# A change to a kernel

A Trainium2 kernel in Tile. Each change is traced through the code before it is run; then its result is given, and at the end why.

## The inputs

From the reference program:

~~~python
kernel_name = 'mk_adj_resnorm_d2_adj_128_4f014b'
~~~

The reference program's inputs, by name, type and shape:

~~~text
x: float32 [16, 1024, 128]
adj: float32 [16, 1024, 1024]
nodemask: float32 [16, 1024]
L0_gnn_weight: float32 [4, 128, 128]
L0_gnn_w_ih: float32 [4, 384, 128]
L0_gnn_w_hh: float32 [4, 384, 128]
L0_gnn_b_ih: float32 [4, 384]
L0_gnn_b_hh: float32 [4, 384]
L1_gnn_Wr1: float32 [128, 128]
L1_gnn_Wx1: float32 [128, 128]
L1_gnn_b1: float32 [128]
L1_gnn_g1: float32 [128]
L1_gnn_be1: float32 [128]
L1_gnn_Wr2: float32 [128, 128]
L1_gnn_Wx2: float32 [128, 128]
L1_gnn_b2: float32 [128]
L1_gnn_g2: float32 [128]
L1_gnn_be2: float32 [128]
L1_gnn_Wr3: float32 [128, 128]
L1_gnn_Wx3: float32 [128, 128]
L1_gnn_b3: float32 [128]
L1_gnn_g3: float32 [128]
L1_gnn_be3: float32 [128]
L1_gnn_Wl: float32 [384, 128]
L1_gnn_bl: float32 [128]
~~~

## The kernel

This version passes the check below. Parts that the changes do not touch are left out, as marked.

~~~python
from contextlib import ExitStack
import concourse.bass as bass
import concourse.tile as tile
from concourse import mybir
from concourse.masks import make_identity
# ... lines 6 to 15 stand in the diff
B = 16
N = 1024
C = 128
NB = N // P
HF = 512
L0 = 4
ROW = 141
# ... lines 23 to 28 stand in the diff
    return bass.AP(tensor=ap_row.tensor, offset=ap_row.offset, ap=[[0, P], [1, n]])
class Dilate:
    def __init__(self, ctx, tc, cst, adj, not_r):
        self.tc, self.nc, self.cst, self.adj, self.not_r = tc, tc.nc, cst, adj, not_r
        nc = self.nc
        pool = lambda name, **k: ctx.enter_context(tc.tile_pool(name=name, **k))
        self.one = pool("d_one", bufs=1)
        self.two = pool("d_two", bufs=2)
        self.small = pool("d_small", bufs=3)
        self.dram = pool("d_dram", bufs=1, space=DRAM)
        self.ps = pool("d_ps", bufs=1, space=PSUM)
        self.removed = [self.dram.tile([N, N], BF, name=f"rt{b}") for b in range(B)]
        self.coef = self.one.tile([B, ROW], F32, name="coef")
        nc.vector.memset(self.coef, 1.0)
        nc.vector.memset(self.coef[:, TAIL + 1:TAIL + 2], -1.0)
        nc.vector.memset(self.coef[:, TAIL + 2:TAIL + 3], -0.5)
        nc.vector.memset(self.coef[:, TAIL + 5:TAIL + 6], 2.0)
        self.stage = self.one.tile([P, B, ROW], BF, name="stage")
        for i, v in ((1, -8.5), (2, 1.0), (3, MAGIC), (4, -MAGIC), (5, 0.0)):
            nc.vector.memset(self.stage[:, :, TAIL + i:TAIL + i + 1], v)
        self.counts = self.one.tile([P, B, NB], F32, name="counts")
        self.free = {}
    def load(self, k, b):
        nc, n0 = self.nc, k * P
        a = self.two.tile([P, N], F32, name="d_a")
        nc.sync.dma_start(a, self.adj[b, n0:n0 + P, :])
        ns = self.one.tile([P, N], U8, name=f"ns{b}")
        self.free[b] = ns
        nc.gpsimd.tensor_scalar(ns[:, n0:], a[:, n0:], 0.0, None, op0=ALU.is_le)
        if k:
            rt = self.two.tile([P, N], BF, name="d_rt")
            nc.sync.dma_start(rt[:, :n0], self.removed[b][n0:n0 + P, :n0])
            nc.vector.scalar_tensor_tensor(ns[:, :n0], a[:, :n0], 0.0, rt[:, :n0],
                                           op0=ALU.is_le, op1=ALU.max)
        nc.vector.tensor_reduce(self.counts[:, b, :], ns.rearrange("p (k j) -> p k j", k=NB),
                                axis=AX.X, op=ALU.add)
        nc.gpsimd.tensor_scalar(self.stage[:, b, k:k + P], ns[:, n0:n0 + P], -1.0, 1.0,
                                op0=ALU.mult, op1=ALU.add)
    def start_chain(self, k):
        nc, st = self.nc, self.stage
# ... lines 69 to 80 left out
    def chain_step(self, k, t):
# ... lines 82 to 93 left out
        lo, hi = k + t + 1, k + P
# ... lines 95 to 103 left out
        col = S[:, t + 1:, k + t]
        nc.vector.scalar_tensor_tensor(col, r[:, :m], 0.0, col, op0=ALU.is_equal, op1=ALU.mult)
    def end_chain(self, k):
        nc = self.nc
        pt = self.ps.tile([P, 4, B], F32, name="d_tr")
        for i in range(4):
            nc.tensor.transpose(pt[:, i, :], self.par[:, :, i], self.cst["ident"][:B, :B])
# ... lines 111 to 119 left out
    def rank(self, k, b):
        nc, n0, row, ns = self.nc, k * P, self.row, self.free[b]
# ... lines 122 to 128 left out
        nc.scalar.activation(x, rk, AF.Identity, bias=row[:, 4, b:b + 1], scale=row[:, 0, b:b + 1])
        nc.scalar.activation(y, rk, AF.Identity, bias=row[:, 5, b:b + 1])
        nc.gpsimd.tensor_tensor(x, x, y, ALU.mult)
        return x
    def remove(self, k, b, x):
        nc, n0, row, ns = self.nc, k * P, self.row, self.free[b]
        nr = self.two.tile([P, N], BF, name="d_nr")
# ... lines 136 to 138 left out
        if later:
            pt = self.ps.tile([P, NB - 1, P], BF, name="d_tr")
            for i in range(later):
                c0 = n0 + (i + 1) * P
                nc.tensor.transpose(pt[:, i, :], nr[:, c0:c0 + P], self.cst["ident_b"])
            rt = self.two.tile([P, NB - 1, P], BF, name="d_rt2")
            nc.scalar.activation(rt[:, :later, :], pt[:, :later, :], AF.Copy, bias=1.0, scale=-1.0)
            nc.sync.dma_start(rows_of(self.removed[b][n0 + P:, n0:n0 + P]), rt[:, :later, :])
    def steps(self):
        for b in range(B):
            self.load(0, b)
            yield 3.0
        for k in range(NB):
            self.start_chain(k)
            for t in range(P):
                self.chain_step(k, t)
                yield 1.9
            self.end_chain(k)
            x = {}
            for i in range(B + 3):
                if i < B:
                    x[i] = self.rank(k, i)
                if 1 <= i <= B:
                    self.remove(k, i - 1, x.pop(i - 1))
                if i >= 3 and k + 1 < NB:
                    self.load(k + 1, i - 3)
                yield 5.0
class Gru:
    def __init__(self, ctx, tc, cst, x, adj, weight, w_ih, w_hh, b_ih, b_hh, summed):
        self.tc, self.nc, self.cst = tc, tc.nc, cst
        self.x, self.adj, self.summed = x, adj, summed
        nc = self.nc
        pool = lambda name, **k: ctx.enter_context(tc.tile_pool(name=name, **k))
# ... lines 172 to 177 stand in the diff
        nc.sync.dma_start(self.w, weight.rearrange("l c d -> c l d"))
        self.wi = self.one.tile([C, L0, 3, C], F32, name="gwi")
        self.wh = self.one.tile([C, L0, 3, C], F32, name="gwh")
        for src, dst in ((w_ih, self.wi), (w_hh, self.wh)):
            for l in range(L0):
                t = self.wk.tile([C, 3, C], F32, name="g_w_in")
                nc.sync.dma_start(t, src[l].rearrange("(g p) c -> p g c", p=C))
                pt = self.ps2.tile([P, 4, P], F32, name="g_hw")
                for g in range(3):
                    nc.tensor.transpose(pt[:, g, :], t[:, g, :], cst["ident"])
                nc.vector.tensor_copy(dst[:, l], pt[:, :3, :])
        self.bi = self.one.tile([C, L0 * 3], F32, name="gbi")
        self.bh = self.one.tile([C, L0 * 3], F32, name="gbh")
        for src, dst in ((b_ih, self.bi), (b_hh, self.bh)):
            t = self.wk.tile([L0 * 3, C], F32, name="g_b_in")
            nc.sync.dma_start(t, src.rearrange("l (g c) -> (l g) c", c=C))
            pt = self.ps2.tile([P, 4, P], F32, name="g_hw")
            nc.tensor.transpose(pt[:, 0, :L0 * 3], t, cst["ident"][:L0 * 3, :L0 * 3])
            nc.vector.tensor_copy(dst, pt[:, 0, :L0 * 3])
        self.bs = self.one.tile([C, L0 * 3], F32, name="gbs")
        nc.vector.tensor_add(self.bs, self.bi, self.bh)
    def load_x(self, b):
        xr = self.one.tile([P, NB, C], F32, name="g_x")
        self.nc.sync.dma_start(xr, rows_of(self.x[b]))
        return xr
    def load_adj(self, b, j):
        a = self.adjp.tile([P, N], F32, name="g_a")
        self.nc.sync.dma_start(a, self.adj[b, j * P:(j + 1) * P, :])
        return a
    def steps(self):
        nc, cst = self.nc, self.cst
        nxt = [self.load_adj(0, j) for j in range(NB)]
        for b in range(B):
            xr, adj = self.load_x(b), nxt
            nxt = []
            h = []
            for f in range(2):
                pt = self.ps2.tile([P, 4, P], F32, name="g_hw")
                for i in range(4):
                    nc.tensor.transpose(pt[:, i, :], xr[:, 4 * f + i, :], cst["ident"])
                ht = self.wk.tile([C, HF], F32, name="g_h", bufs=5)
                nc.scalar.copy(ht, pt.rearrange("p a b -> p (a b)"))
                h.append(ht)
            yield 3.0
            for l in range(L0):
                hw = []
                for f in range(2):
                    pt = self.ps2.tile([P, 4, C], F32, name="g_hw")
                    for i in range(4):
                        nc.tensor.matmul(pt[:, i, :], h[f][:, i * P:(i + 1) * P], self.w[:, l, :],
                                         start=True, stop=True)
                    ht = self.wk.tile([P, 4, C], F32, name="g_hws", bufs=3)
                    nc.scalar.copy(ht, pt)
                    hw.append(ht)
                yield 2.0
# ... lines 233 to 239 stand in the diff
                                         start=(j == 0), stop=(j == NB - 1))
                        if last:
                            nxt.append(self.load_adj(b + 1, j))
                    m = self.wk.tile([C, HF], F32, name="g_ms")
                    nc.scalar.copy(m, pm)
                    yield 7.0
                    gate = []
                    for g in range(2):
                        pg = self.ps3.tile([C, HF], F32, name="g_g")
                        nc.tensor.matmul(pg, self.wh[:, l, g, :], h[f], start=True, stop=False)
                        nc.tensor.matmul(pg, self.wi[:, l, g, :], m, start=False, stop=True)
                        s = self.wk.tile([C, HF], F32, name=f"g_s{g}")
                        nc.scalar.activation(s, pg, AF.Sigmoid, bias=self.bs[:, 3 * l + g:3 * l + g + 1])
                        gate.append(s)
                    r, z = gate
                    ph = self.ps3.tile([C, HF], F32, name="g_g")
                    nc.tensor.matmul(ph, self.wh[:, l, 2, :], h[f], start=True, stop=True)
                    px = self.ps3.tile([C, HF], F32, name="g_g")
                    nc.tensor.matmul(px, self.wi[:, l, 2, :], m, start=True, stop=True)
                    nc.vector.scalar_tensor_tensor(r, ph, self.bh[:, 3 * l + 2:3 * l + 3], r,
                                                   op0=ALU.add, op1=ALU.mult)
                    nc.vector.tensor_add(r, px, r)
                    nc.scalar.activation(r, r, AF.Tanh, bias=self.bi[:, 3 * l + 2:3 * l + 3])
                    hn = self.wk.tile([C, HF], F32, name="g_h", bufs=5)
                    nc.gpsimd.tensor_tensor(hn, h[f], r, ALU.subtract)
# ... lines 265 to 269 left out
            for f in range(2):
                pt = self.ps2.tile([P, 4, P], F32, name="g_hw")
                for i in range(4):
                    nc.tensor.transpose(pt[:, i, :], h[f][:, i * P:(i + 1) * P], cst["ident"])
                for i in range(4):
                    k = 4 * f + i
                    nc.vector.scalar_tensor_tensor(xr[:, k, :], pt[:, i, :], cst["mask"][:, k, b:b + 1],
                                                   xr[:, k, :], op0=ALU.mult, op1=ALU.add)
            nc.sync.dma_start(rows_of(self.summed[b]), xr)
            yield 3.0
def interleave(streams):
    live = [[g, total, 0.0] for g, total in streams]
    while live:
        s = min(live, key=lambda s: s[2] / s[1])
        try:
            s[2] += next(s[0])
        except StopIteration:
            live.remove(s)
class Norm:
    def __init__(self, nc, pool, eps):
        self.nc, self.pool, self.eps = nc, pool, eps
    def __call__(self, out, rows):
        nc = self.nc
        st = self.pool.tile([P, NB, 6], F32, name="ln_st")
        mv = self.pool.tile([P, NB, 2], F32, name="ln_mv")
        for k in range(NB):
            nc.vector.bn_stats(st[:, k, :], rows[:, k, :])
        for k in range(NB):
            nc.vector.bn_aggr(mv[:, k, :], st[:, k, :])
        rs = self.pool.tile([P, NB], F32, name="ln_rs")
        nc.scalar.activation(rs, mv[:, :, 1], AF.Sqrt, bias=self.eps)
        nc.vector.reciprocal(rs, rs)
# ... lines 302 to 308 stand in the diff
    one = pool("s_one", bufs=1)
    keep = pool("s_keep", bufs=1)
    wk = pool("s_wk", bufs=2)
    dram = pool("s_dram", bufs=1, space=DRAM)
    ps2 = pool("s_ps2", bufs=2, space=PSUM)
    wr = one.tile([C, 3, C], F32, name="wr")
    wx = one.tile([C, 3, C], F32, name="wx")
    wl = one.tile([C, 3, C], F32, name="wl")
    for i in range(3):
        nc.sync.dma_start(wr[:, i, :], W[2 * i])
        nc.sync.dma_start(wx[:, i, :], W[2 * i + 1])
    nc.sync.dma_start(wl, Wl.rearrange("(k c) e -> c k e", c=C))
    blb = one.tile([P, C], F32, name="blb")
    nc.sync.dma_start(blb, bcast_row(bl, C))
    vr = one.tile([9, C], F32, name="vr")
    for i, v in enumerate(vec):
        nc.sync.dma_start(vr[i:i + 1, :], v.rearrange("(o c) -> o c", o=1))
    vt = one.tile([C, 9], F32, name="vt")
    pv = ps2.tile([P, 4, P], F32, name="s_tr")
    nc.tensor.transpose(pv[:, 0, :9], vr, ident[:9, :9])
    nc.vector.tensor_copy(vt, pv[:, 0, :9])
    ones = one.tile([P, P], F32, name="ones")
    nc.vector.memset(ones, 1.0)
    eps = one.tile([P, 1], F32, name="eps")
# ... lines 333 to 338 left out
    def transposed(src, n, evac):
        pt = ps2.tile([P, 4, P], F32, name="s_tr")
        for i in range(4):
            nc.tensor.transpose(pt[:, i, :], src(i), ident)
        dst = wk.tile([P, 4, P], F32, name=n, bufs=3)
        evac(dst, pt)
        return dst
    def sage(l, b, rows, ht, at, rd, mf, stats, psa, pso):
# ... lines 347 to 352 left out
        for f in range(2):
# ... lines 354 to 361 left out
            bias = vt[:, 3 * l:3 * l + 1]
# ... lines 363 to 397 left out
    with ExitStack() as c1:
        atp = pool("a_at", c1, bufs=3)
        nrp = pool("a_nr", c1, bufs=3)
        ld = pool("a_ld", c1, bufs=2)
        pse = pool("a_pse", c1, bufs=2, space=PSUM)
        psa = pool("a_psa", c1, bufs=1, space=PSUM)
        pso = pool("a_pso", c1, bufs=2, space=PSUM)
        stats = one.tile([C, 2 * B, 6], F32, name="bn_st0")
        for b in range(B):
            s = ld.tile([P, NB, C], F32, name="a_s")
            nc.sync.dma_start(s, rows_of(summed[b]))
            nr = []
            for f in range(2):
                t = nrp.tile([P, 4, N], BF, name="a_nr")
                nc.sync.dma_start(t, rows_of(not_r[b][f * HF:(f + 1) * HF, :]))
                nr.append(t)
            norm(s, s)
            nc.sync.dma_start(rows_of(x1[b]), s)
            ht = [transposed(lambda i: s[:, 4 * f + i, :], "s_t4",
                             lambda d, p: nc.scalar.copy(d, p)).rearrange("p a b -> p (a b)")
                  for f in range(2)]
            rows = [s[:, 4 * f:4 * f + 4, :] for f in range(2)]
            at4 = [atp.tile([P, 4, N], F32, name="a_at") for _ in range(2)]
            at = [at4[j // 4][:, j % 4, :] for j in range(NB)]
# ... lines 422 to 427 stand in the diff
                    for i in range(4):
                        j = 4 * f + i
                        nc.tensor.transpose(pe[:, i, :], a[:, j * P:(j + 1) * P], ident)
                    nc.vector.tensor_mul(at4[f][:, :, k * P:(k + 1) * P], pe,
                                         nr[f][:, :, k * P:(k + 1) * P])
            rd = wk.tile([P, N], F32, name="s_rd", bufs=1)
            for f in range(2):
                pd = pso.tile([P, HF], F32, name="s_o")
                for j in range(NB):
                    nc.tensor.matmul(pd, ones, at[j][:, f * HF:(f + 1) * HF],
                                     start=(j == 0), stop=(j == NB - 1))
                nc.vector.tensor_scalar(rd[:, f * HF:(f + 1) * HF], pd, 1.0, None, op0=ALU.max)
            nc.vector.reciprocal(rd, rd)
            nc.sync.dma_start(rdeg[b], rd[0:1, :])
            for f in range(2):
                nc.sync.dma_start(adj_t[b][4 * f:4 * f + 4].rearrange("k p n -> p k n"), at4[f])
            mf = row_tile("s_mf", mask[b])
            sage(0, b, rows, ht, at, rd, mf, stats, psa, pso)
        affine = batch_norm(0, stats)
    acc_pool = pool("s_acc", bufs=1)
    acc = [None] * B
    def project(l, b, ht, pp):
        for f in range(2):
            po = pp.tile([C, HF], F32, name="s_p")
# ... lines 452 to 458 left out
    with ExitStack() as c2:
# ... lines 460 to 463 left out
        for l in (1, 2):
            stats = one.tile([C, 2 * B, 6], F32, name=f"bn_st{l}")
            for b in range(B):
# ... lines 467 to 471 left out
                rd = row_tile("s_rd", rdeg[b])
                mf = row_tile("s_mf", mask[b])
                ht = normed(b)
                rows = [transposed(lambda i: ht[f][:, i * P:(i + 1) * P], "s_t4",
# ... lines 476 to 479 left out
    with ExitStack() as c3:
        ld = pool("c_ld", c3, bufs=2)
        psp = pool("c_psp", c3, bufs=2, space=PSUM)
        for b in range(B):
            s = ld.tile([P, NB, C], F32, name="c_x")
            nc.sync.dma_start(s, rows_of(x1[b]))
            ht = normed(b)
            project(2, b, ht, psp)
            for f in range(2):
                pt = ps2.tile([P, 4, P], F32, name="s_tr")
                for i in range(4):
                    nc.tensor.transpose(pt[:, i, :], acc[b][f][:, i * P:(i + 1) * P], ident)
                for i in range(4):
                    k = 4 * f + i
                    m = cst["mask"][:, k, b:b + 1]
                    y = wk.tile([P, C], F32, name="c_y")
                    nc.vector.scalar_tensor_tensor(y, pt[:, i, :], m, blb, op0=ALU.mult, op1=ALU.add)
                    nc.vector.scalar_tensor_tensor(s[:, k, :], y, m, s[:, k, :],
                                                   op0=ALU.mult, op1=ALU.add)
            norm(s, s)
            nc.sync.dma_start(rows_of(out[b]), s)
def make_consts(tc, one, wk, ps, nodemask):
    nc = tc.nc
    ident = one.tile([P, P], F32, name="ident")
    make_identity(nc, ident)
    ident_b = one.tile([P, P], BF, name="ident_b")
    nc.vector.tensor_copy(ident_b, ident)
    one_col = one.tile([P, 1], BF, name="one_col")
    nc.vector.memset(one_col, 1.0)
    nm = wk.tile([B, N], F32, name="nm_in")
    nc.sync.dma_start(nm, nodemask)
    pm = ps.tile([P, NB, B], F32, name="nm_ps")
    for k in range(NB):
        nc.tensor.transpose(pm[:, k, :], nm[:, k * P:(k + 1) * P], ident[:B, :B])
    mask = one.tile([P, NB, B], F32, name="mask")
    nc.vector.tensor_copy(mask, pm)
    t = wk.tile([P, NB, B], F32, name="nm_t")
    nc.vector.tensor_scalar(t, mask, 0.0, 4106.0, op0=ALU.is_equal, op1=ALU.mult)
# ... lines 518 to 536 stand in the diff
        with ExitStack() as c:
            gru = Gru(c, tc, cst, x, adj, weight, w_ih, w_hh, b_ih, b_hh, summed)
            dil = Dilate(c, tc, cst, adj, not_r)
            c.enter_context(tc.manual_schedule(engines={mybir.EngineType.DVE}))
# ... lines 541 to 546 stand in the diff
        + ["L1_gnn_Wl", "L1_gnn_bl"])
def kernel(**inputs):
    import numpy as _np
    import concourse.bacc as _bacc
    from concourse.bass_utils import run_bass_kernel_spmd as _run
    nc = _bacc.Bacc("TRN2", target_bir_lowering=False, num_devices=1)
    arrays, ap = {}, {}
    for name in _INS:
        a = _np.ascontiguousarray(inputs[name])
        arrays[f"in_{name}_dram"] = a
        ap[name] = nc.dram_tensor(f"in_{name}_dram", a.shape, mybir.dt.from_np(a.dtype),
                                  kind="ExternalInput").ap()
    out = nc.dram_tensor("out_0_dram", (B, N, C), F32, kind="ExternalOutput").ap()
    with tile.TileContext(nc) as tc:
        kernel_body(
            tc, ap["x"], ap["adj"], ap["nodemask"],
            *[ap[f"L0_gnn_{n}"] for n in ("weight", "w_ih", "w_hh", "b_ih", "b_hh")],
            W=[ap[f"L1_gnn_{n}{i}"] for i in (1, 2, 3) for n in ("Wr", "Wx")],
            vec=[ap[f"L1_gnn_{n}{i}"] for i in (1, 2, 3) for n in ("b", "g", "be")],
            Wl=ap["L1_gnn_Wl"], bl=ap["L1_gnn_bl"], out=out)
    r = _run(nc, [arrays], core_ids=[0])
    return r.results[0]["out_0_dram"]
~~~

## The check

Each version is built for the chip and then run in the instruction-level simulator with its race detector on. The run must end, and the outputs must be finite and agree with the reference within bounds. A version can fail by a data race, a semaphore race, a deadlock, NaN or inf, wrong values, a read of memory that it has not written, or a refusal by the build. The simulator fills memory that was never written with NaN and refuses most reads of bytes that still belong to an earlier tile. Tile gives a tile its slot at its first write; tiles of one tag take their slots in the order in which the code first writes them, while other ready work may be reordered; a deadlock over slots is found when the kernel is built.

## Change 1, to the kernel above

~~~diff
--- before.py
+++ after.py
@@ -6,10 +6,14 @@
 from concourse._compat import with_exitstack
 F32 = mybir.dt.float32
 BF = mybir.dt.bfloat16
+F16 = mybir.dt.float16
+FR = mybir.dt.float32r
+I32 = mybir.dt.int32
 U8 = mybir.dt.uint8
 AF = mybir.ActivationFunctionType
 ALU = mybir.AluOpType
 AX = mybir.AxisListType
+ET = mybir.EngineType
 PSUM = bass.MemoryType.PSUM
 DRAM = bass.MemoryType.DRAM
 P = 128
@@ -23,6 +27,7 @@
 TAIL = 135
 RKW = 144
 MAGIC = 8388608.0
+HALVES = 4194304.0
 def rows_of(ap):
     return ap.rearrange("(k p) c -> p k c", p=P)
 def bcast_row(ap_row, n):
@@ -172,6 +177,7 @@
         self.one = pool("g_one", bufs=1)
         self.adjp = pool("g_adj", bufs=10)
         self.wk = pool("g_wk", bufs=2)
+        self.ps1 = pool("g_ps1", bufs=1, space=PSUM)
         self.ps2 = pool("g_ps2", bufs=2, space=PSUM)
         self.ps3 = pool("g_ps3", bufs=3, space=PSUM)
         self.w = self.one.tile([C, L0, C], F32, name="gw")
@@ -233,7 +239,7 @@
                 new = []
                 for f in range(2):
                     cols = slice(f * HF, (f + 1) * HF)
-                    pm = self.ps2.tile([C, HF], F32, name="g_m")
+                    pm = self.ps1.tile([C, HF], F32, name="g_m")
                     last = l == L0 - 1 and f == 1 and b + 1 < B
                     for j in range(NB):
                         nc.tensor.matmul(pm, hw[j // 4][:, j % 4, :], adj[j][:, cols],
@@ -302,7 +308,7 @@
         for k in range(NB):
             nc.vector.tensor_scalar(out[:, k, :], rows[:, k, :], mv[:, k, 0:1], rs[:, k:k + 1],
                                     op0=ALU.subtract, op1=ALU.mult)
-def sage_layers(ctx, tc, cst, adj, mask, not_r, summed, x1, W, vec, Wl, bl, out):
+def sage_layers(ctx, tc, cst, adj, mask, not_r, summed, x1, W, vec, Wl, bl, out, bad=None):
     nc = tc.nc
     ident = cst["ident"]
     pool = lambda name, c=ctx, **k: c.enter_context(tc.tile_pool(name=name, **k))
@@ -422,6 +428,11 @@
             for k in range(NB):
                 a = ld.tile([P, N], F32, name="a_a")
                 nc.sync.dma_start(a, adj[b, k * P:(k + 1) * P, :])
+                if bad is not None:
+                    junk = ld.tile([P, N], F16, name="a_junk", bufs=1)
+                    c = B // FixPoint.G * NB + b * NB + k
+                    nc.vector.scalar_tensor_tensor(junk, a, 0.0, a, op0=ALU.is_gt, op1=ALU.not_equal,
+                                                   accum_out=bad[:, c:c + 1])
                 nc.vector.scalar_tensor_tensor(a, a, 0.0, nr[k // 4][:, k % 4, :], op0=ALU.max, op1=ALU.mult)
                 for f in range(2):
                     pe = pse.tile([P, 4, P], F32, name="a_pe")
@@ -518,19 +529,417 @@
     first = one.tile([P, NB, B], BF, name="first")
     nc.vector.tensor_scalar(first, t, -10.0, None, op0=ALU.add)
     return {"ident": ident, "ident_b": ident_b, "one_col": one_col, "mask": mask, "first": first}
-@with_exitstack
-def kernel_body(ctx: ExitStack, tc: tile.TileContext, x, adj, nodemask,
-                            weight, w_ih, w_hh, b_ih, b_hh, W, vec, Wl, bl, out):
+class FixPoint:
+    G = 4
+    LOTS = 6
+    def __init__(self, ctx, tc, cst, adj, not_r, bad):
+        self.tc, self.nc, self.cst, self.adj, self.not_r, self.bad = tc, tc.nc, cst, adj, not_r, bad
+        nc, G = self.nc, self.G
+        pool = lambda name, **k: ctx.enter_context(tc.tile_pool(name=name, **k))
+        self.one = pool("f_one", bufs=1)
+        self.two = pool("f_two", bufs=1)
+        self.rows = pool("f_rows", bufs=self.LOTS)
+        self.wide = pool("f_wide", bufs=3)
+        self.rts = pool("f_rts", bufs=4)
+        self.small = pool("f_small", bufs=2)
+        self.ps = pool("f_ps", bufs=1, space=PSUM)
+        tri = self.one.tile([P, P], F32, name="f_tri32")
+        nc.vector.memset(tri, 1.0)
+        nc.gpsimd.affine_select(tri, tri, pattern=[[1, P]], compare_op=ALU.is_ge, fill=0.0,
+                                base=0, channel_multiplier=-1)
+        self.tri = self.one.tile([P, P], BF, name="f_tri")
+        nc.vector.tensor_copy(self.tri, tri)
+        self.first = self.one.tile([P, NB, B], F32, name="f_first")
+        nc.vector.tensor_scalar(self.first, cst["mask"], 0.0, -8192.0, op0=ALU.is_equal, op1=ALU.mult)
+        self.zero = self.one.tile([P, 1], F32, name="f_zero")
+        nc.vector.memset(self.zero, 0.0)
+        self.const = self.one.tile([P, 3, G], F32, name="f_const")
+        for i, v in enumerate((0.0, 1.0, HALVES)):
+            nc.vector.memset(self.const[:, i, :], v)
+        self.todo = [(k, b0) for b0 in range(0, B, G) for k in range(NB)]
+        self.loaded = {}
+        self.left = {}
+    def load(self, c):
+        nc, i, g = self.nc, c // self.G, c % self.G
+        if i >= len(self.todo):
+            return
+        k, b0 = self.todo[i]
+        a = self.rows.tile([P, N], F32, name="f_a")
+        nc.sync.dma_start(a, self.adj[b0 + g, k * P:(k + 1) * P, :])
+        self.loaded[i, g] = a
+    def params(self, num):
+        nc, G = self.nc, self.G
+        q = self.small.tile([P, 4, G], F32, name="f_q")
+        t = self.small.tile([P, 2, G], F32, name="f_t")
+        zero, one, halves = (self.const[:, i, :] for i in range(3))
+        stt = nc.vector.scalar_tensor_tensor
+        stt(t[:, 0, :], num, 0.25 + 2.0 ** -14, halves, op0=ALU.mult, op1=ALU.add)
+        stt(q[:, 0, :], num, 10.5, one, op0=ALU.is_gt, op1=ALU.mult)
+        stt(t[:, 1, :], t[:, 0, :], HALVES, q[:, 0, :], op0=ALU.subtract, op1=ALU.mult)
+        stt(q[:, 1, :], t[:, 1, :], -3.0, zero, op0=ALU.mult, op1=ALU.add)
+        stt(q[:, 2, :], num, 1.5, t[:, 1, :], op0=ALU.is_le, op1=ALU.max)
+        return q
+    def read_back(self, i, g):
+        if i >= len(self.todo) or not self.todo[i][0]:
+            return
+        k, b0 = self.todo[i]
+        rt = self.rts.tile([P, NB - 1, P], BF, name="f_rt")
+        self.nc.sync.dma_start(rt[:, :k, :], self.not_r[b0 + g, :k * P, k * P:k * P + P]
+                               .rearrange("(j p) n -> p j n", p=P))
+        self.left[i, g] = rt
+    def turn(self, i, g):
+        k = self.todo[i][0]
+        if k:
+            rt = self.left.pop((i, g))
+            pt = self.ps.tile([P, NB, P], BF, name="f_tr")
+            for j in range(k):
+                self.nc.tensor.transpose(pt[:, j, :], rt[:, j, :], self.cst["ident_b"])
+            self.pt = pt
+    def count(self, i, g, a, rank):
+        nc = self.nc
+        k, b0 = self.todo[i]
+        if k:
+            nc.vector.tensor_mul(a[:, :k * P], a[:, :k * P], self.pt[:, :k, :].rearrange("p k n -> p (k n)"))
+        start = self.first[:, k, b0 + g:b0 + g + 1]
+        nc.vector.tensor_copy(rank[:, g, 0:1], start)
+        nc.vector.tensor_tensor_scan(rank[:, g, 1:N + 1], self.zero.to_broadcast([P, N]), a,
+                                     start, op0=ALU.add, op1=ALU.add)
+    def steps(self):
+        nc, G = self.nc, self.G
+        for c in range(self.LOTS):
+            self.load(c)
+        end = None
+        for i, (k, b0) in enumerate(self.todo):
+            n0 = k * P
+            diag = slice(n0, n0 + P)
+            after = slice(n0 + 1, n0 + 1 + P)
+            a = [self.loaded.pop((i, g)) for g in range(G // 2)]
+            rank = self.two.tile([P, G, N + 2], F16, name="f_rank")
+            if end:
+                end(2)
+                self.read_back(i, 1)
+                end(3)
+            a += [self.loaded.pop((i, g)) for g in range(G // 2, G)]
+            yield
+            if end:
+                end(4)
+                self.read_back(i, 2)
+                self.read_back(i, 3)
+            yield
+            self.turn(i, 0)
+            self.count(i, 0, a[0], rank)
+            yield
+            self.turn(i, 1)
+            yield
+            self.count(i, 1, a[1], rank)
+            yield
+            self.turn(i, 2)
+            self.count(i, 2, a[2], rank)
+            yield
+            low = self.small.tile([P, G, P], BF, name="f_low")
+            for g in range(G):
+                nc.gpsimd.affine_select(low[:, g, :], a[g][:, diag], pattern=[[-1, P]],
+                                        compare_op=ALU.is_gt, fill=0.0, base=0, channel_multiplier=1)
+            yield
+            self.turn(i, 3)
+            self.count(i, 3, a[3], rank)
+            yield
+            pt = self.ps.tile([P, G, P], BF, name="f_pd")
+            for g in range(G):
+                nc.tensor.transpose(pt[:, g, :], low[:, g, :], self.cst["ident_b"])
+            yield
+            yield
+            q = self.params(rank[:, :, N])
+            u = self.diag_u(rank[:, :, after], q)
+            yield
+            both = self.small.tile([P, G, P], BF, name="f_both")
+            for g in range(G):
+                nc.vector.tensor_mul(both[:, g, :], a[g][:, diag], pt[:, g, :])
+            yield
+            x = self.removed(u, q, both)
+            yield
+            yield
+            rd = self.small.tile([P, G, P], F16, name="f_rd")
+            pd, num = self.less(x, rank)
+            q = self.params(num)
+            nc.vector.tensor_sub(rd, rank[:, :, after], pd)
+            u = self.diag_u(rd, q)
+            yield
+            yield
+            x = self.removed(u, q, both)
+            yield
+            pd, num = self.less(x, rank)
+            q = self.params(num)
+            if k + 1 < NB:
+                dn = self.small.tile([P, G], F32, name="f_dn")
+                nc.vector.tensor_mul(dn, pd[:, :, P - 1], q[:, 0, :])
+                nc.vector.tensor_sub(q[:, 3, :], q[:, 1, :], dn)
+            nc.vector.tensor_sub(rank[:, :, after], rank[:, :, after], pd)
+            us = {}
+            self.wide_u(k, 0, us, rank, q)
+            self.wide_u(k, 1, us, rank, q)
+            yield
+            s = self.small.tile([P, G, P], BF, name="f_s")
+            def end(g, i=i, k=k, b0=b0, n0=n0, diag=diag, us=us, q=q, a=a, s=s, x=x, both=both):
+                if g == G:
+                    nc.gpsimd.tensor_tensor(s, s, x, ALU.add)
+                    junk = self.small.tile([P, G, P], F16, name="f_ud")
+                    nc.vector.scalar_tensor_tensor(junk, s, 1.0, both, op0=ALU.mult, op1=ALU.not_equal,
+                                                   accum_out=self.bad[:, i:i + 1])
+                    return
+                nr = self.wide.tile([P, N], BF, name="f_nr")
+                nc.vector.scalar_tensor_tensor(nr, us[g], q[:, 2, g:g + 1], a[g],
+                                               op0=ALU.not_equal, op1=ALU.is_ge)
+                nc.sync.dma_start(self.not_r[b0 + g, n0:n0 + P, :], nr)
+                self.load(G * i + g + self.LOTS)
+                nc.gpsimd.tensor_tensor(s[:, g, :], nr[:, diag], both[:, g, :], ALU.mult)
+            end(0)
+            self.wide_u(k, 2, us, rank, q)
+            self.wide_u(k, 3, us, rank, q)
+            yield
+            self.read_back(i + 1, 0)
+            end(1)
+            yield
+        for g in range(2, G + 1):
+            end(g)
+    def diag_u(self, rd, q):
+        u = self.small.tile([P, self.G, P], F16, name="f_ud")
+        for g in range(self.G):
+            self.nc.scalar.activation(u[:, g, :], rd[:, g, :], AF.Abs, bias=q[:, 1, g:g + 1],
+                                      scale=q[:, 0, g:g + 1])
+        return u
+    def removed(self, u, q, both):
+        x = self.small.tile([P, self.G, P], BF, name="f_x")
+        for g in range(self.G):
+            self.nc.vector.scalar_tensor_tensor(x[:, g, :], u[:, g, :], q[:, 2, g:g + 1], both[:, g, :],
+                                                op0=ALU.is_equal, op1=ALU.mult)
+        return x
+    def less(self, x, rank):
+        pd = self.ps.tile([P, self.G, P], F32, name="f_pd")
+        for g in range(self.G):
+            self.nc.tensor.matmul(pd[:, g, :], x[:, g, :], self.tri, start=True, stop=True)
+        num = self.small.tile([P, self.G], F32, name="f_num")
+        self.nc.vector.tensor_sub(num, rank[:, :, N], pd[:, :, P - 1])
+        return pd, num
+    def wide_u(self, k, g, us, rank, q):
+        nc, n1 = self.nc, k * P + P
+        u = self.wide.tile([P, N], F16, name="f_u")
+        nc.scalar.activation(u[:, :n1], rank[:, g, 1:1 + n1], AF.Abs,
+                             bias=q[:, 1, g:g + 1], scale=q[:, 0, g:g + 1])
+        if k + 1 < NB:
+            nc.scalar.activation(u[:, n1:], rank[:, g, 1 + n1:N + 1], AF.Abs,
+                                 bias=q[:, 3, g:g + 1], scale=q[:, 0, g:g + 1])
+        us[g] = u
+class Gated:
+    def __init__(self, ctx, tc, cst, x, adj, weight, w_ih, w_hh, b_ih, b_hh, summed):
+        self.tc, self.nc, self.cst = tc, tc.nc, cst
+        self.x, self.adj, self.summed = x, adj, summed
+        nc = self.nc
+        pool = lambda name, **k: ctx.enter_context(tc.tile_pool(name=name, **k))
+        self.one = pool("h_one", bufs=1)
+        self.adjp = pool("h_adj", bufs=NB)
+        self.wk = pool("h_wk", bufs=2)
+        self.ps1 = pool("h_ps1", bufs=1, space=PSUM)
+        self.ps3 = pool("h_ps3", bufs=3, space=PSUM)
+        self.wi = self.one.tile([C, L0, 3, C], F32, name="h_wi")
+        self.wh = self.one.tile([C, L0, 3, C], F32, name="h_wh")
+        self.bi = self.one.tile([C, L0 * 3], F32, name="h_bi")
+        self.bh = self.one.tile([C, L0 * 3], F32, name="h_bh")
+        self.bs = self.one.tile([C, L0 * 3], F32, name="h_bs")
+        self.prepare(weight, w_ih, w_hh, b_ih, b_hh)
+    def prepare(self, weight, w_ih, w_hh, b_ih, b_hh):
+        nc, ident = self.nc, self.cst["ident"]
+        tr = lambda: self.ps1.tile([P, 4, P], F32, name="h_tr")
+        for l in range(L0):
+            w = self.wk.tile([C, 1, C], F32, name="h_w")
+            nc.sync.dma_start(w[:, 0, :], weight[l])
+            pt = tr()
+            nc.tensor.transpose(pt[:, 0, :], w[:, 0, :], ident)
+            wt = self.wk.tile([C, C], F32, name="h_wt")
+            nc.vector.tensor_copy(wt, pt[:, 0, :])
+            for src, dst in ((w_ih, self.wi), (w_hh, self.wh)):
+                t = self.wk.tile([C, 3, C], F32, name="h_w_in")
+                nc.sync.dma_start(t, src[l].rearrange("(g p) c -> p g c", p=C))
+                pt = tr()
+                for g in range(3):
+                    nc.tensor.transpose(pt[:, g, :], t[:, g, :], ident)
+                nc.vector.tensor_copy(dst[:, l], pt[:, :3, :])
+            pt = tr()
+            nc.tensor.matmul(pt[:, :3, :], wt, self.wi[:, l], start=True, stop=True)
+            nc.vector.tensor_copy(self.wi[:, l], pt[:, :3, :])
+        for src, dst in ((b_ih, self.bi), (b_hh, self.bh)):
+            t = self.wk.tile([L0 * 3, C], F32, name="h_b_in")
+            nc.sync.dma_start(t, src.rearrange("l (g c) -> (l g) c", c=C))
+            pt = tr()
+            nc.tensor.transpose(pt[:, 0, :L0 * 3], t, ident[:L0 * 3, :L0 * 3])
+            nc.vector.tensor_copy(dst, pt[:, 0, :L0 * 3])
+        nc.vector.tensor_add(self.bs, self.bi, self.bh)
+    def stream(self, s):
+        return self.Stream(self, s)
+    class Stream:
+        def __init__(self, top, s):
+            self.top, self.s, self.nc, self.b = top, s, top.nc, s
+            self.hi = top.wk.tile([P, NB, C], FR, name=f"h_hi{s}", bufs=1)
+            self.lo = top.wk.tile([P, NB, C], FR, name=f"h_lo{s}", bufs=1)
+            self.ht = top.wk.tile([C, N], F32, name=f"h_h{s}", bufs=1)
+            self.adj, self.x = [None] * NB, {}
+        def load_adj(self, b, j):
+            if b < B:
+                self.adj[j] = self.top.adjp.tile([P, N], FR, name=f"h_a{self.s}")
+                self.nc.gpsimd.dma_start(self.adj[j], self.top.adj[b, j * P:(j + 1) * P, :])
+        def load_x(self, b):
+            if b < B:
+                self.x[b] = self.top.wk.tile([P, NB, C], F32, name="h_x", bufs=3)
+                self.nc.sync.dma_start(self.x[b], rows_of(self.top.x[b]))
+        def split(self, f, src, whole):
+            nc = self.nc
+            rows = slice(4 * f, 4 * f + 4)
+            nc.scalar.copy(self.hi[:, rows, :], src)
+            if whole is not src:
+                nc.scalar.copy(whole, src)
+            nc.gpsimd.tensor_tensor(self.lo[:, rows, :], whole, self.hi[:, rows, :].bitcast(F32), ALU.subtract)
+        def turn(self, f):
+            pt = self.top.ps1.tile([P, 4, P], F32, name="h_tr")
+            for i in range(4):
+                k = 4 * f + i
+                self.nc.tensor.transpose(pt[:, i, :], self.ht[:, k * P:(k + 1) * P], self.top.cst["ident"])
+            return pt
+        def next_layer(self, f):
+            self.split(f, self.turn(f), self.top.wk.tile([P, 4, P], F32, name="h_w"))
+        def begin(self, f):
+            nc = self.nc
+            x = self.x[self.b]
+            pt = self.top.ps1.tile([P, 4, P], F32, name="h_tr")
+            for i in range(4):
+                nc.tensor.transpose(pt[:, i, :], x[:, 4 * f + i, :], self.top.cst["ident"])
+            nc.scalar.copy(self.ht[:, f * HF:(f + 1) * HF], pt.rearrange("p a b -> p (a b)"))
+        def begin_rows(self):
+            x = self.x[self.b]
+            for f in range(2):
+                rows = slice(4 * f, 4 * f + 4)
+                self.split(f, x[:, rows, :], x[:, rows, :])
+        def finish(self, f):
+            nc, b = self.nc, self.b
+            x, mask = self.x[b], self.top.cst["mask"]
+            pt = self.turn(f)
+            y = self.top.wk.tile([P, 4, P], F32, name="h_w")
+            for i in range(4):
+                nc.scalar.activation(y[:, i, :], pt[:, i, :], AF.Copy, scale=mask[:, 4 * f + i, b:b + 1])
+            rows = slice(4 * f, 4 * f + 4)
+            nc.gpsimd.tensor_tensor(x[:, rows, :], x[:, rows, :], y, ALU.add)
+            if f == 1:
+                nc.sync.dma_start(rows_of(self.top.summed[b]), self.x.pop(b))
+    def layer(self, st, l, aside):
+        nc, wk, ps1 = self.nc, self.wk, self.ps1
+        half = [slice(f * HF, (f + 1) * HF) for f in range(2)]
+        pm = [ps1.tile([C, HF], F32, name=f"h_m{f}") for f in range(2)]
+        n = 0
+        for part in (st.hi, st.lo):
+            for j in range(NB):
+                if j % 4 == 0:
+                    aside(n)
+                    n += 1
+                for f in range(2):
+                    nc.tensor.matmul(pm[f], part[:, j, :], st.adj[j][:, half[f]],
+                                     start=(j == 0 and part is st.hi), stop=(j == NB - 1 and part is st.lo))
+        aside(4)
+        ms = []
+        for f in range(2):
+            m = wk.tile([C, HF], F32, name="h_ms")
+            nc.scalar.copy(m, pm[f])
+            ms.append(m)
+        bias = lambda t, g: t[:, 3 * l + g:3 * l + g + 1]
+        w = lambda t, g: t[:, l, g, :]
+        def gate(*mm):
+            pg = self.ps3.tile([C, HF], F32, name="h_g")
+            for i, (lhs, rhs) in enumerate(mm):
+                nc.tensor.matmul(pg, lhs, rhs, start=(i == 0), stop=(i == len(mm) - 1))
+            return pg
+        for f in range(2):
+            h, m = st.ht[:, half[f]], ms[f]
+            r = wk.tile([C, HF], F32, name="h_r")
+            z = wk.tile([C, HF], F32, name="h_z")
+            zh = wk.tile([C, HF], F32, name="h_zh")
+            pr = gate((w(self.wh, 0), h), (w(self.wi, 0), m))
+            nc.scalar.activation(r, pr, AF.Sigmoid, bias=bias(self.bs, 0))
+            ph = gate((w(self.wh, 2), h))
+            nc.vector.scalar_tensor_tensor(r, ph, bias(self.bh, 2), r, op0=ALU.add, op1=ALU.mult)
+            px = gate((w(self.wi, 2), m))
+            nc.vector.tensor_add(r, px, r)
+            nc.scalar.activation(r, r, AF.Tanh, bias=bias(self.bi, 2))
+            aside(5 if f == 0 else 7)
+            pz = gate((w(self.wh, 1), h), (w(self.wi, 1), m))
+            nc.scalar.activation(z, pz, AF.Sigmoid, bias=bias(self.bs, 1))
+            nc.gpsimd.tensor_tensor(zh, z, h, ALU.mult)
+            nc.vector.scalar_tensor_tensor(r, z, 1.0, r, op0=ALU.subtract, op1=ALU.mult)
+            nc.gpsimd.tensor_tensor(h, zh, r, ALU.subtract)
+            aside(6 if f == 0 else 8)
+    def run(self, steps):
+        streams = [self.stream(s) for s in range(2)]
+        for st in streams:
+            for j in range(NB):
+                st.load_adj(st.b, j)
+            st.load_x(st.b)
+        first = streams[0]
+        first.begin_rows()
+        for f in range(2):
+            first.begin(f)
+        for b0 in range(0, B, 2):
+            for l in range(L0):
+                for s in range(2):
+                    st, ot = streams[s], streams[1 - s]
+                    self.layer(st, l, self.beside(ot, l, s, b0, steps))
+        last = streams[1]
+        for f in range(2):
+            last.finish(f)
+        for _ in steps:
+            pass
+    def beside(self, ot, l, s, b0, steps):
+        before = l if s == 0 else l + 1
+        if before in (0, L0):
+            old = not (s == 0 and b0 == 0)
+            new = not (s == 1 and b0 + 2 >= B)
+            jobs = {5: [], 6: [], 7: [], 8: []}
+            nxt = ot.b + 2 if old else ot.b
+            def begin_rows():
+                ot.b = nxt
+                ot.begin_rows()
+                ot.begin(0)
+            if old:
+                jobs[5].append(lambda: ot.finish(0))
+                jobs[6].append(lambda: ot.finish(1))
+                jobs[0] = [lambda: ot.load_x(nxt)]
+                for j in range(NB):
+                    jobs.setdefault(j // 2, []).append(lambda j=j: ot.load_adj(nxt, j))
+            if new:
+                jobs[7].append(begin_rows)
+                jobs[8].append(lambda: ot.begin(1))
+        else:
+            jobs = {5: [lambda: ot.next_layer(0)], 6: [lambda: ot.next_layer(1)]}
+        def aside(n):
+            next(steps, None)
+            for job in jobs.get(n, ()):
+                job()
+            if n == 8:
+                next(steps, None)
+        return aside
+def flagged(tc, one, bad):
     nc = tc.nc
-    flagp = ctx.enter_context(tc.tile_pool(name="flagp", bufs=1))
-    ft = flagp.tile([1, 1], mybir.dt.int32, name="flag")
-    nc.vector.memset(ft, 1)
-    flag = nc.values_load(ft[0:1, 0:1], min_val=0, max_val=1, skip_runtime_bounds_check_because="flag")
-    with tc.If(flag > 0), ExitStack() as ctx:
-        one = ctx.enter_context(tc.tile_pool(name="consts", bufs=1))
+    with tc.tile_pool(name="l_wk", bufs=1) as wk, tc.tile_pool(name="l_ps", bufs=1, space=PSUM) as ps:
+        t = wk.tile([P, 1], F32, name="l_max")
+        nc.vector.tensor_reduce(t, bad, axis=AX.X, op=ALU.max)
+        nc.vector.tensor_scalar(t, t, 0.0, None, op0=ALU.not_equal)
+        col = wk.tile([P, 1], F32, name="l_col")
+        nc.vector.memset(col, 1.0)
+        pt = ps.tile([P, 1], F32, name="l_sum")
+        nc.tensor.matmul(pt[:1], t, col, start=True, stop=True)
+        f = one.tile([1, 1], I32, name="l_flag")
+        nc.vector.tensor_scalar(f, pt[:1], 0.5, None, op0=ALU.is_gt)
+    return nc.values_load(f[0:1, 0:1], min_val=0, max_val=1,
+                          skip_runtime_bounds_check_because="0 or 1 by is_gt")
+def general(tc, cst, x, adj, nodemask, weight, w_ih, w_hh, b_ih, b_hh, W, vec, Wl, bl, out):
+    with ExitStack() as ctx:
         dram = ctx.enter_context(tc.tile_pool(name="dram", bufs=1, space=DRAM))
-        with tc.tile_pool(name="c_wk", bufs=1) as wk, tc.tile_pool(name="c_ps", bufs=1, space=PSUM) as ps:
-            cst = make_consts(tc, one, wk, ps, nodemask)
         not_r = [dram.tile([N, N], BF, name=f"nr{b}") for b in range(B)]
         summed = [dram.tile([N, C], F32, name=f"sum{b}") for b in range(B)]
         x1 = [dram.tile([N, C], F32, name=f"x1_{b}") for b in range(B)]
@@ -541,6 +950,28 @@
             interleave([(dil.steps(), 16 * 3.0 + NB * (P * 1.9 + (B + 3) * 5.0)),
                         (gru.steps(), B * (6.0 + L0 * 26.0))])
         sage_layers(ctx, tc, cst, adj, nodemask, not_r, summed, x1, W, vec, Wl, bl, out)
+@with_exitstack
+def kernel_body(ctx: ExitStack, tc: tile.TileContext, x, adj, nodemask,
+                            weight, w_ih, w_hh, b_ih, b_hh, W, vec, Wl, bl, out):
+    nc = tc.nc
+    one = ctx.enter_context(tc.tile_pool(name="consts", bufs=1))
+    with tc.tile_pool(name="c_wk", bufs=1) as wk, tc.tile_pool(name="c_ps", bufs=1, space=PSUM) as ps:
+        cst = make_consts(tc, one, wk, ps, nodemask)
+    bad = one.tile([P, B // FixPoint.G * NB + B * NB], F32, name="bad")
+    with ExitStack() as ctx:
+        dram = ctx.enter_context(tc.tile_pool(name="e_dram", bufs=1, space=DRAM))
+        not_r = dram.tile([B, N, N], BF, name="e_nr")
+        summed = [dram.tile([N, C], F32, name=f"e_sum{b}") for b in range(B)]
+        x1 = [dram.tile([N, C], F32, name=f"e_x1_{b}") for b in range(B)]
+        with ExitStack() as c:
+            gru = Gated(c, tc, cst, x, adj, weight, w_ih, w_hh, b_ih, b_hh, summed)
+            fix = FixPoint(c, tc, cst, adj, not_r, bad)
+            c.enter_context(tc.manual_schedule(engines={ET.PE, ET.DVE, ET.Activation, ET.Pool, ET.SP}))
+            gru.run(fix.steps())
+        sage_layers(ctx, tc, cst, adj, nodemask, [not_r[b] for b in range(B)], summed, x1, W, vec,
+                    Wl, bl, out, bad)
+    with tc.If(flagged(tc, one, bad) > 0):
+        general(tc, cst, x, adj, nodemask, weight, w_ih, w_hh, b_ih, b_hh, W, vec, Wl, bl, out)
 _INS = (["x", "adj", "nodemask"]
         + [f"L0_gnn_{n}" for n in ("weight", "w_ih", "w_hh", "b_ih", "b_hh")]
         + [f"L1_gnn_{n}{i}" for i in (1, 2, 3) for n in ("Wr", "Wx", "b", "g", "be")]
~~~

### Trace

1. Hunks, in order.
 - Imports: names F16, FR, I32, ET; constant HALVES = 2^22.
 - `Gru`: tag `g_m` moves from `ps2` (2 banks) to a new `ps1` (1 bank).
 - `sage_layers`: optional `bad`; tag `a_junk`, F16 [P,1024], one slot; `bad` column 32 + 8b + k.
 - `FixPoint`: tags `f_*`, PSUM `f_tr` and `f_pd`, DRAM `not_r`.
 - `Gated`: tags `h_*`, PSUM `h_tr`, `h_m0`, `h_m1`, `h_g`.
 - `flagged`, `general`, `kernel_body`: a fast path always, then the old path under `tc.If`.

2. PSUM. Fast path: `h_tr`, `h_m0`, `h_m1` take 3 banks, `h_g` takes 3, `f_tr` ([P,8,128] BF = 2048 bytes) takes 1, and `f_pd` (at most [P,4,128] F32 = 2048) takes 1. That is 8 of 8. `c_ps` closes before them. In `general` the `g_m` change frees one bank.

3. SBUF on the fast path, bytes per partition.
 - Constants: 512+256+32+512+256+640+32 = 2240.
 - `h_one`: 2·6144+192 = 12480. `h_adj`: 2·8·4096 = 65536.
 - `h_wk`: `h_w` 4096, `h_wt` 1024, `h_w_in` 3072, `h_b_in` 1024, hi/lo 16384, `h_h` 8192, `h_x` 12288, and ms, r, z, zh 16384; together 62464.
 - `f_*`: 1376 + rank 8224 + rows 24576 + wide 12288 + rts 7168 + small 12608 = 66240.
 - Total 208960. The Trainium skill's SBUF page leaves about 208 KiB = 212992 usable, so about 4 KB remain. The sums for sage and `general` cannot be formed because of left-out lines; their growth is about 2.7 KB and 0.6 KB.

4. Do the `f_a` slots close a cycle? Six slots; lot c uses the slot of lot c−6. `end(g)` of block i writes `nr` from `a[g]` and then calls `self.load(G * i + g + self.LOTS)`, lot 4i+g+6, which replaces lot 4i+g. Block 0 pops lots 0 to 3. Block 1 pops 4 and 5 (preloaded), then 6 and 7 (from `end(0)`, `end(1)` of block 0). Block 31 pops 124 to 127; later loads return at `i >= len(self.todo)`. Every pop follows its load, and every reuse follows its last reader.

5. Other rings under the all-engine manual order. `f_u`: u0, u1, then `end(0)` reads u0, then u2 and u3 take the third slot and u0's. `f_nr` has each reader issued with it. `f_q`: three per block on two slots; the third lives into the next block, but `end(3)` precedes the next `params`. `f_rt`: four read-backs are issued before `turn(i,0)`, on four slots. `f_tr`: `turn(i,1)`, `count(i,1)`, `turn(i,2)`, so one slot is consumed before reuse. `f_pd`: transpose, read for `both`, first `less`, `rd` read, second `less`, final subtraction. Every release depends on instructions written earlier, so in-order engines have no cycle here.

6. `h_x` has three slots. At b0=2, s=0, l=0: live are b=2 and b=1, and `load_x(3)` takes the third; `finish` pops b=1 before `begin_rows` sets `ot.b`. At b0=0, s=0, `old` is false and nothing loads. At b0=14, s=1, l=3, nxt=16 makes both loads return, and only stream 0 finishes; stream 1 finishes after the loop. The `h_a` reload occurs after that stream's four layers.

7. Is `hi` ready per layer? During s=0, l=1, `next_layer` prepares stream 1, whose layer 0 has finished. During s=1, l=0, it prepares stream 0 for layer 1. `begin_rows` passes two separately built slices, so `whole is not src` is probably true and `x` is copied onto itself. The access patterns are equal and the fp32 value is unchanged, so only time is lost.

8. Operand legality. `h_a` casts F32 to FR through `nc.gpsimd.dma_start`; the Trainium skill's DMA page says casts need GpSimd. Pool operands are all SBUF: `lo` is formed from `whole`, not from `pt`. Each Vector operation has at most one PSUM tensor input. BF transposes write unit-step runs of 128. Matmul widths are 512, 384, 128 and 1.

9. Folded weights: `wt` = W^T, so the product is W·wi, and aggregating h before multiplying is algebraically the same. hi+lo restores the precision of h; `adj` at FR is exact for 0/1.

10. Is removal symmetric? `nr = (u != q2) >= a` gives 1 where a was zeroed by an earlier row. That looks as if a removed edge survives in its lower half. However, sage's `tensor_mul(at4..., pe, nr...)` multiplies (a·nr) transposed by nr, giving a·nr[i,j]·nr[j,i]. The suspicion falls away.

11. Ranks in F16: counts up to 1024 are exact. A masked row starts at −8192 and is rounded, but q0=0, t1=0, q2=1 and u=0, so nothing is removed there. At num=20, t0 − HALVES is 5, q1 is −15, and u equals 5 at ranks 10 and 20. Half steps are representable. The rule for 2 to 10 neighbours (q2=0, remove all) cannot be matched with the old code, whose lines are left out.

12. Unconverged blocks: `s = nr·both + x` against `both` goes to `bad[:, i]`, i from 0 to 31. Non-binary adjacency goes to columns 32 to 159. All 160 columns are written before `flagged` reads them. A nonzero count runs `general`, which rewrites `out`.

13. Unwritten bytes: `rank` columns 1 to 1024 are read, and the scan writes them. For k=7, `after` is 897 to 1024. `q[:, 3]` is read only where k<7, when it is written. `rt` and `pt` are read only up to k. `pt[:1]` is what the matmul wrote. No gap.

14. DRAM: `read_back(i+1, 0)` follows `end(0)` in the code, `read_back(i, 1)` follows `end(1)`, and 2 and 3 follow `end(3)`. Tile orders these tracked accesses. `general` has its own DRAM pool.

15. Weighing. No certain fault appears. The riskiest new access is the six-slot `f_a` reload; the line that closes it is the `nr` computation before `self.load` in `end`. What remains is a builder check on the F16 scan output, unseen space in sage or `general`, and the small-degree rule. The forecast is that the version passes.

Verdict before the run: it passes the check (chance of passing: 77 in 100).

### Result

The version passed the check. It also gave the right result on a Trainium2 chip.

## Why change 1 passed

A near version deadlocked:

~~~text
DeadlockException: Deadlock detected!
Tile h_x_1513 (needed by I-1514, InstDMACopy from kernel.py::793) is waiting for a slot of tag 'h_x' (without tag= or offset=, a tile's tag is its name) of pool 'h_wk' (bufs=3); all of that tag's slots are held by h_x_1345, h_x_309, h_x_327.
Tile f_nr_1756 (needed by I-1757, InstTensorScalarPtr from kernel.py::691) is waiting for a slot of tag 'f_nr' (without tag= or offset=, a tile's tag is its name) of pool 'f_wide' (bufs=3); all of that tag's slots are held by f_nr_1719, f_nr_1739, f_nr_1748.
If the tiles on a line above must be live at the same time, raise bufs= for their tag or give some of them another tag.
[cut]
~~~

From that version to this one:

~~~diff
--- before.py
+++ after.py
@@ -909,4 +909,5 @@
                 jobs[5].append(lambda: ot.finish(0))
                 jobs[6].append(lambda: ot.finish(1))
+                jobs[0] = [lambda: ot.load_x(nxt)]
                 for j in range(NB):
                     jobs.setdefault(j // 2, []).append(lambda j=j: ot.load_adj(nxt, j))
@@ -916,6 +917,4 @@
         else:
             jobs = {5: [lambda: ot.next_layer(0)], 6: [lambda: ot.next_layer(1)]}
-            if before == L0 - 1:
-                jobs[8] = [lambda: ot.load_x(ot.b + 2)]
         def aside(n):
             next(steps, None)
~~~

The easiest place to break was `h_x`: pool `h_wk` gives it three slots through `bufs=3`, and the loads sit on SP, whose order `manual_schedule` fixes.

In this version `jobs[0] = [lambda: ot.load_x(nxt)]` runs in the layer whose `jobs[5]` and `jobs[6]` finish the same stream. At b0=0, s=1, l=3, batches 0 and 1 are live and 2 takes the third slot; batch 0 then finishes. At b0=2, s=0, l=0, batches 1 and 2 are live and 3 takes the third.

The near version loaded at `before == L0 - 1`. At s=1, l=2 it loaded batch 2, so 0, 1 and 2 filled the tag. At s=0, l=3 it asked for batch 3, while batch 0 finishes only in the following s=1, l=3. That fits the message: `h_x_1513` waits on three held slots. The `f_nr` wait follows likely because the stores of `nr` use `nc.sync` too and stand behind the blocked load, as does the store of `x` in `finish`.

The rule comes from the code and the message: a fourth live tile was requested ahead, in fixed order, of the release it needs.

The trace in hindsight. The forecast was right. Step 6 decided it: it counted "live are b=2 and b=1, and `load_x(3)` takes the third", and a recount at the earlier load of batch 2 also gives three. Step 15 named the `f_a` reload as the riskiest access; the near run shows `h_x` as the break that occurred, and step 6 had already closed it. The SBUF total of step 3 recounts to 208960, leaving about 4 KB. Steps 3 and 11 left doubts on unprinted lines: space in sage and `general`, and the rule for 2 to 10 neighbours. The pass settles space and, for the inputs run, the values; it also settles the builder doubt on the F16 scan.

To carry over. When a prefetch is moved in a kernel whose engine order is fixed by hand, count the live tiles of its tag at the new place and check that the release of the slot it needs is issued before it, not in a later layer.
